# A change to a kernel

A Trainium2 kernel in Tile for eight cores. Each change is traced through the code before it is run; then its result is given, and at the end why.

## The inputs

From the reference program:

~~~python
kernel_name = 'mk_adj_resnorm_d1_adj_r2_68ea5c'
_drawn_inputs = setup_float32
def setup_float32(seed: int=0):
    np.random.seed(seed)
    _w = jnp.asarray
    def _rec_inputs():
        import jax
        import jax.numpy as jnp
        _gk = jax.random.key(0)
        x = -0.0005207 + 1.001 * jax.random.normal(jax.random.fold_in(_gk, 1), (4096, 128), jnp.float32)
        _a = jax.random.bernoulli(jax.random.fold_in(_gk, 2), 0.000976562, (4096, 4096))
        _a = jnp.logical_or(_a, jnp.eye(4096, dtype=bool))
        _af = _a.astype(jnp.float32)
        adj = _af
        return (x, adj)
    x, adj = _rec_inputs()
    def _L0_gnn_setup():
        import jax, jax.numpy as jnp
        import numpy as np
        N = 4096
        D_IN = 128
        D_OUT = 128
        key = jax.random.key(0)
        k_x, k_a, k_w, k_bias = jax.random.split(key, 4)
        x = jax.random.normal(k_x, (N, D_IN), dtype=jnp.float32)
        A_shape = jax.random.randint(k_a, (N, N), 0, 2).astype(jnp.float32)
        A_shape = A_shape.at[jnp.arange(N), jnp.arange(N)].set(1.0)
        lim = 1.0 / np.sqrt(D_IN)
        W = jax.random.uniform(k_w, (D_OUT, D_IN), jnp.float32, -lim, lim)
        bias = jax.random.uniform(k_bias, (D_OUT,), jnp.float32, -lim, lim)
        b = jnp.ones((1,), dtype=jnp.float32)
        return {'x': x, 'A_shape': A_shape, 'W': W, 'bias': bias, 'b': b}
    _L0_gnn_all = _L0_gnn_setup()
    _L0_gnn_in = {k: v for k, v in _L0_gnn_all.items() if k in ('W', 'bias', 'b')}
    del _L0_gnn_all
    return {'x': x, 'adj': adj, 'L0_gnn_W': _L0_gnn_in['W'], 'L0_gnn_bias': _L0_gnn_in['bias'], 'L0_gnn_b': _L0_gnn_in['b']}
def setup_float32(seed=0):
    import zlib
    import numpy as np
    out = dict(_drawn_inputs(seed))
    spreads = {}
    factors = {}
    for name, (base, spread) in spreads.items():
        noise = np.random.default_rng([zlib.crc32(name.encode()), seed]).standard_normal(out[name].shape)
        drawn = base * np.exp(spread * noise) if base else spread * noise
        out[name] = jnp.asarray(drawn.astype(out[name].dtype))
    for name, factor in factors.items():
        out[name] = (out[name] * factor).astype(out[name].dtype)
    return out
def setup_inputs():
    return {k: jnp.asarray(v).astype(jnp.bfloat16) for k, v in setup_float32(0).items()}
~~~

## The kernel

This version passes the check below.

~~~python
from concourse import bass, mybir
import concourse.masks as masks
from concourse.libnrt import PhysicalAddress, get_dma_mask_from_physical, logical_to_physical_core_id
F32 = mybir.dt.float32
I32 = mybir.dt.int32
BF = mybir.dt.bfloat16
ACT = mybir.ActivationFunctionType
ALU = mybir.AluOpType
AX = mybir.AxisListType
N, D, P, B = 4096, 128, 128, 512
DW = D + 2
POOL, SP = mybir.EngineType.Pool, mybir.EngineType.SP
def input_shard_spec():
    return {}
def _route(arm, rank):
    base = arm.logical - arm.logical % 8
    pa = PhysicalAddress.from_phys(logical_to_physical_core_id(base + rank, arm.node_id_4), node_id=arm.node_id_4)
    return pa
def _mask(src, dst):
    return get_dma_mask_from_physical(src.phys, dst.phys)
ORDER = """
S0 at0 th0 xt2 at1 xe2 ex0 S1 th1 e2_0 e1_0 ex1 et0 S2 es0 at2 th2 e2_1 oj0 e1_1 xt3 ex2 S3 oc0 xe3 et1 th3 e1_2
av0 e2_2 at3 ex3 S4 es1 at4 th4 e2_3 et2 e1_3 oj1 ex4 es2 S5 oc1 X1 av1 th5 e1_4 et3 e2_4 oj2 ex5 es3 S6 oc2 at5 th6
et4 e1_5 xt4 ex6 S7 es4 oj3 xe4 th7 e2_6 at6 oc3 X2 av2 ex7 e1_6 S8 et6 th8 oj4 es6 av4 ex8 oc4 S9 av3 th9 at7 oj6
ex9 e1_7 av5 oc6 X3 W1 ra1 at8 at9 e1_8 av6 W2 ra2 e1_9 av7 av8 W3 ra3 av9
""".split()
STEPS = [(1, 0), (1, 1), (2, 0), (2, 1), (3, 0), (0, 0), (3, 1), (0, 1), (4, 0), (4, 1)]
LAST = {1: 1, 2: 3, 3: 6}
def kernel(tc, ins, outs):
    nc = tc.nc
    x, adj, W, bias, b = ins["x"], ins["adj"], ins["L0_gnn_W"], ins["L0_gnn_bias"], ins["L0_gnn_b"]
    out = outs[0]
    pid = nc.sync.partition_id()
    off = [nc.sync.snap(((pid + k) % 8) * B) for k in range(5)]
    with (
        tc.sbuf_pool(name="const", bufs=1) as cp,
        tc.sbuf_pool(name="work", bufs=4) as wp,
        tc.psum_pool(name="ps_s", bufs=1) as ps_s,
        tc.psum_pool(name="ps_a", bufs=2) as ps_a,
        tc.psum_pool(name="ps_e", bufs=1) as ps_e,
        tc.psum_pool(name="ps_o", bufs=1) as ps_o,
        tc.manual_schedule(engines={mybir.EngineType.PE, mybir.EngineType.Activation, mybir.EngineType.DVE,
                                    mybir.EngineType.Pool, mybir.EngineType.SP}),
    ):
        bb = cp.tile([P, 1], BF, name="bb")
        wt = cp.tile([P, D], BF, name="wt")
        bias_r = cp.tile([1, D], BF, name="bias_r")
        ones_r = cp.tile([1, P], BF, name="ones_r")
        xN = cp.tile([P, 4, DW], BF, name="xN")
        xI = cp.tile([P, 4, D], BF, name="xI")
        xq = {k: cp.tile([P, 4, D], BF, name=f"xq{k}") for k in (1, 2)}
        x1 = {k: cp.tile([P, 4, DW], BF, name=f"x1_{k}") for k in (1, 2, 3, 4)}
        x1[0] = xN
        aIJ = {k: cp.tile([P, 4, B], BF, name=f"aij{k}") for k in range(5)}
        aJI = {k: cp.tile([P, 4, B], BF, name=f"aji{k}") for k in (1, 2, 3)}
        eps = cp.tile([P, 1], F32, name="eps")
        warm = cp.tile([P, B], BF, name="warm")
        idf = cp.tile([P, P], F32, name="idf")
        idb = cp.tile([P, P], BF, name="idb")
        bs = cp.tile([P, 1], F32, name="bs")
        def rows(k):
            return x[bass.ds(off[k], B), :].rearrange("(p t) d -> p t d", t=4)
        def load_ij(k):
            nc.sync.dma_start(
                out=aIJ[k][:],
                in_=adj[bass.ds(off[0], B), bass.ds(off[k], B)].rearrange("(t p) j -> p t j", p=P))
        def load_ji(k):
            nc.sync.dma_start(
                out=aJI[k][:],
                in_=adj[bass.ds(off[k], B), bass.ds(off[0], B)].rearrange("(p t) j -> p t j", t=4))
        nc.scalar.preload_act_table(ACT.Sqrt)
        nc.scalar.dma_start(out=bb[:], in_=b[:].partition_broadcast(P))
        nc.gpsimd.memset(warm[:], 0.0)
        nc.gpsimd.memset(xN[:, :, D:DW], 1.0)
        for k in (1, 2, 3, 4):
            nc.gpsimd.memset(x1[k][:, :, D:DW], 1.0)
        nc.gpsimd.memset(eps[:], 1e-5)
        nc.gpsimd.memset(ones_r[:], 1.0)
        nc.sync.dma_start(out=xN[:, :, 0:D], in_=x[bass.ds(off[0], B), :].rearrange("(t p) d -> p t d", p=P))
        nc.sync.dma_start(out=xq[1][:], in_=rows(1))
        nc.sync.dma_start(out=xq[2][:], in_=rows(2))
        load_ij(1)
        load_ji(1)
        nc.sync.dma_start(out=x1[1][:, :, 0:D], in_=rows(1))
        nc.sync.dma_start(out=x1[3][:, :, 0:D], in_=rows(3))
        load_ij(2)
        load_ji(2)
        nc.sync.dma_start(out=x1[2][:, :, 0:D], in_=rows(2))
        nc.sync.dma_start(out=x1[4][:, :, 0:D], in_=rows(4))
        load_ij(3)
        load_ji(3)
        load_ij(0)
        load_ij(4)
        nc.sync.dma_start(out=xI[:], in_=rows(0))
        nc.sync.dma_start(out=wt[:], in_=W[:, :])
        nc.sync.dma_start(out=bias_r[:], in_=bias[:].rearrange("(o d) -> o d", o=1))
        masks.make_identity(nc, idf[:])
        wps = ps_e.tile([P, B], F32, name="oj")
        for _ in range(9):
            nc.tensor.matmul(out=wps[:], lhsT=warm[:, 0:P], rhs=warm[:], start=True, stop=True)
        nc.vector.tensor_copy(out=idb[:], in_=idf[:])
        nc.vector.tensor_scalar(out=bs[:], in0=bb[:], scalar1=0.125, scalar2=None, op0=ALU.mult)
        ss = cp.tile([P, 12], F32, name="ss")
        nrm = cp.tile([P, 12], F32, name="nrm")
        rn = cp.tile([P, 12], F32, name="rn")
        junk = cp.tile([P, D], BF, name="junk")
        junk2 = cp.tile([P, D], BF, name="junk2")
        xnN = cp.tile([P, 4, D], BF, name="xnN")
        xnq = {k: cp.tile([P, 4, D], BF, name=f"xnq{k}") for k in (2, 3, 4)}
        xnT = {k: cp.tile([P, 4, P], BF, name=f"xnT{k}") for k in range(5)}
        ownT = cp.tile([P, 4, P], BF, name="ownT")
        def sq(src, c, eng):
            for t in ((0, 1) if eng == "a" else (2, 3)):
                if eng == "a":
                    nc.scalar.activation(out=junk[:], in_=src[:, t, 0:D], func=ACT.Square,
                                         accum_out=ss[:, c + t:c + t + 1])
                else:
                    nc.vector.scalar_tensor_tensor(out=junk2[:], in0=src[:, t, 0:D], scalar=1.0, in1=src[:, t, 0:D],
                                                   op0=ALU.mult, op1=ALU.mult, accum_out=ss[:, c + t:c + t + 1])
        sq(xN, 0, "a")
        sq(xN, 0, "v")
        nc.scalar.activation(out=nrm[:, 0:4], in_=ss[:, 0:4], func=ACT.Sqrt)
        sq(xq[1], 4, "a")
        sq(xq[1], 4, "v")
        pt1 = ps_a.tile([P, 4, P], BF, name="at")
        for t in range(4):
            nc.tensor.transpose(out=pt1[:, t], in_=xq[1][:, t], identity=idb[:])
        sq(xq[2], 8, "a")
        nc.vector.reciprocal(out=rn[:, 0:4], in_=nrm[:, 0:4])
        pt0 = ps_a.tile([P, 4, P], BF, name="at")
        for t in range(4):
            nc.vector.tensor_scalar(out=xnN[:, t], in0=xN[:, t, 0:D], scalar1=rn[:, t:t + 1], scalar2=None,
                                    op0=ALU.mult)
            nc.tensor.transpose(out=pt0[:, t], in_=xnN[:, t], identity=idb[:])
        nc.vector.tensor_scalar(out=ownT[:], in0=pt0[:], scalar1=bs[:, 0:1], scalar2=None, op0=ALU.mult)
        sq(xq[2], 8, "v")
        nc.scalar.activation(out=nrm[:, 4:12], in_=ss[:, 4:12], func=ACT.Sqrt)
        nc.scalar.preload_act_table_set("exp_and_others")
        nc.vector.tensor_copy(out=xnT[1][:], in_=pt1[:])
        nc.vector.reciprocal(out=rn[:, 4:12], in_=nrm[:, 4:12])
        nc.vector.tensor_copy(out=xnT[0][:], in_=pt0[:])
        for t in range(4):
            nc.vector.tensor_scalar(out=xnq[2][:, t], in0=xq[2][:, t], scalar1=rn[:, 8 + t:9 + t], scalar2=None,
                                    op0=ALU.mult)
        def prep(k):
            s2 = wp.tile([P, 4, D], F32, name="sq")
            sk = cp.tile([P, 4], F32, name=f"sk{k}")
            rk = cp.tile([P, 4], F32, name=f"rk{k}")
            t1 = cp.tile([P, 4], F32, name=f"t1{k}")
            xs = x1[k][:, :, 0:D]
            nc.gpsimd.tensor_tensor(out=s2[:], in0=xs, in1=xs, op=ALU.mult)
            w = D
            while w > 1:
                w //= 2
                o = s2[:, :, 0:w] if w > 1 else sk[:].unsqueeze(2)
                nc.gpsimd.tensor_tensor(out=o, in0=s2[:, :, 0:w], in1=s2[:, :, w:2 * w], op=ALU.add)
            nc.gpsimd.tensor_scalar(out=rk[:].bitcast(I32), in0=sk[:].bitcast(I32), scalar1=-0.5,
                                    scalar2=float(0x5F3759DF), op0=ALU.mult, op1=ALU.add)
            for _ in range(3):
                nc.gpsimd.tensor_tensor(out=t1[:], in0=rk[:], in1=rk[:], op=ALU.mult)
                nc.gpsimd.tensor_tensor(out=t1[:], in0=t1[:], in1=sk[:], op=ALU.mult)
                nc.gpsimd.tensor_scalar(out=t1[:], in0=t1[:], scalar1=-0.5, scalar2=1.5, op0=ALU.mult, op1=ALU.add)
                nc.gpsimd.tensor_tensor(out=rk[:], in0=rk[:], in1=t1[:], op=ALU.mult)
            nc.gpsimd.tensor_tensor(out=xnq[k][:], in0=xs, in1=rk[:].unsqueeze(2).to_broadcast([P, 4, D]),
                                    op=ALU.mult)
        prep(3)
        prep(4)
        acc = [ps_o.tile([P, 2, DW], F32, name=f"acc{a}") for a in range(2)]
        send = {k: cp.tile([P, 4, DW], BF, name=f"send{k}") for k in (1, 2, 3)}
        recv = {k: cp.tile([P, 4, DW], BF, name=f"recv{k}") for k in (1, 2, 3)}
        first = [True, True]
        def accumulate(it, lhsT, rhs):
            a = it // 2
            nc.tensor.matmul(out=acc[a][:, it % 2], lhsT=lhsT, rhs=rhs, start=first[a], stop=True,
                             skip_group_check=True)
            first[a] = False
        T = {}
        def op_S(n):
            k, half = STEPS[n]
            T["s", n] = s = ps_s.tile([P, 2, B], F32, name="s")
            for h in range(2):
                nc.tensor.matmul(out=s[:, h], lhsT=xnT[k][:, 2 * half + h],
                                 rhs=ownT[:].rearrange("p t q -> p (t q)"), start=True, stop=True)
        def op_th(n):
            k, half = STEPS[n]
            s = T.pop(("s", n))
            T["tt", n] = tt = wp.tile([P, 2, B], F32, name="tt")
            if k == 1:
                for h in range(2):
                    c = 4 + 2 * half + h
                    nc.scalar.activation(out=tt[:, h], in_=s[:, h], func=ACT.Tanh, scale=rn[:, c:c + 1])
            else:
                nc.scalar.activation(out=tt[:], in_=s[:], func=ACT.Tanh)
        def op_ex(n):
            tt = T.pop(("tt", n))
            T["g", n] = g = wp.tile([P, 2, B], BF, name="g")
            nc.scalar.activation(out=g[:], in_=tt[:], func=ACT.Exp, scale=8.0)
        def op_at(n):
            k, half = STEPS[n]
            T["at", n] = at = ps_a.tile([P, 2, 4, P], BF, name="at")
            for h in range(2):
                jt = 2 * half + h
                for it in range(4):
                    src = aIJ[k][:, it, jt * P:(jt + 1) * P] if k == 0 else \
                        aIJ[k][:, it].rearrange("p (q t) -> p t q", t=4)[:, jt]
                    nc.tensor.transpose(out=at[:, h, it], in_=src, identity=idb[:])
        def op_e1_(n):
            at = T.pop(("at", n))
            T["e1", n] = e1 = wp.tile([P, 2, B], BF, name="e1")
            nc.vector.tensor_tensor(out=e1[:], in0=T["g", n][:], in1=at[:].rearrange("p h t q -> p h (t q)"),
                                    op=ALU.mult)
        def op_av(n):
            k, half = STEPS[n]
            e1 = T.pop(("e1", n))
            for pr in range(2):
                for h in range(2):
                    ev = e1[:, h].rearrange("p (q t) -> p t q", t=4)
                    for it in (2 * pr, 2 * pr + 1):
                        accumulate(it, ev[:, it], x1[k][:, 2 * half + h])
        def op_e2_(n):
            k, half = STEPS[n]
            T["e2", n] = e2 = wp.tile([P, 2, B], BF, name="e2")
            nc.vector.tensor_tensor(out=e2[:], in0=T["g", n][:], in1=aJI[k][:, 2 * half:2 * half + 2], op=ALU.mult)
        def op_et(n):
            e2 = T.pop(("e2", n))
            T["et", n] = et = ps_e.tile([P, 2, 4, P], BF, name="et")
            for h in range(2):
                for it in range(4):
                    nc.tensor.transpose(out=et[:, h, it], in_=e2[:, h, it * P:(it + 1) * P], identity=idb[:])
        def op_es(n):
            et = T.pop(("et", n))
            T["ets", n] = ets = wp.tile([P, 2, 4, P], BF, name="ets")
            nc.vector.tensor_copy(out=ets[:].rearrange("p h t q -> p (h t q)").bitcast(F32),
                                  in_=et[:].rearrange("p h t q -> p (h t q)").bitcast(F32))
        def op_oj(n):
            ets = T.pop(("ets", n))
            T["oj", n] = oj = ps_e.tile([P, 2, DW], F32, name="oj")
            for h in range(2):
                for it in range(4):
                    nc.tensor.matmul(out=oj[:, h], lhsT=ets[:, h, it], rhs=xN[:, it],
                                     start=(h == 0 and it == 0), stop=True, skip_group_check=True)
        def op_oc(n):
            k, half = STEPS[n]
            nc.vector.tensor_copy(out=send[k][:, 2 * half:2 * half + 2], in_=T.pop(("oj", n))[:])
        def op_xt(k):
            T["xt", k] = pt = ps_a.tile([P, 4, P], BF, name="at")
            for q in range(4):
                nc.tensor.transpose(out=pt[:, q], in_=xnq[k][:, q], identity=idb[:])
        def op_xe(k):
            nc.vector.tensor_copy(out=xnT[k][:], in_=T.pop(("xt", k))[:])
        every = cp.tile([P, 2, 8, 2 * D], BF, name="every")
        mine = cp.tile([P, 2, 2 * D], BF, name="mine")
        outv = out.rearrange("(r p t) d -> p r (t d)", r=8, t=4)
        cc_cm = tc.collective(replica_groups=[list(range(8))],
                              shared_outs=[recv[1][:], recv[2][:], recv[3][:], every[:, 0], every[:, 1]], sems=5)
        with cc_cm as cc:
            def op_X(k):
                for arm in tc.SwitchCoreId([POOL], n=128):
                    dst = _route(arm, (arm.logical % 8 + k) % 8)
                    cc.remote_dma(recv[k][:], send[k][:], remote_sem=cc.sems[k - 1], pid=dst.pnc,
                                  routing_id=dst.rid, dma_engine_mask=_mask(arm.pa, dst))
            def op_W(k):
                for arm in tc.SwitchCoreId([POOL], n=128):
                    src = _route(arm, (arm.logical % 8 - k) % 8)
                    cc.wait_inc(cc.sems[k - 1], _mask(src, arm.pa).bit_count(), acquire=[recv[k][:]])
            def op_ra(k):
                for it in range(4):
                    accumulate(it, idb[:], recv[k][:, it])
            fns = dict(S=op_S, th=op_th, ex=op_ex, at=op_at, e1_=op_e1_, av=op_av, e2_=op_e2_, et=op_et, es=op_es,
                       oj=op_oj, oc=op_oc, xt=op_xt, xe=op_xe, X=op_X, W=op_W, ra=op_ra)
            for tok in ORDER:
                cut = -1
                fns[tok[:cut]](int(tok[cut:]))
            nc.scalar.preload_act_table(ACT.Sqrt)
            wp_ = ps_a.tile([P, P], BF, name="at")
            nc.tensor.transpose(out=wp_[:], in_=wt[:], identity=idb[:])
            wT = cp.tile([P, D], BF, name="wT")
            nc.scalar.copy(out=wT[:], in_=wp_[:])
            y = ps_s.tile([P, 2, B], F32, name="s")
            rs = cp.tile([P, 2, 2], F32, name="rs")
            st = cp.tile([P, 4, 6], F32, name="st")
            mv = cp.tile([P, 4, 2], F32, name="mv")
            sd = cp.tile([P, 2, 2], F32, name="sd")
            rstd = cp.tile([P, 2, 2], F32, name="rstd")
            for a in range(2):
                for q in range(2):
                    nc.tensor.matmul(out=y[:, a, q * D:(q + 1) * D], lhsT=idb[:], rhs=xI[:, 2 * a + q],
                                     start=(q == 0), stop=True, skip_group_check=True)
                    nc.tensor.matmul(out=y[:, a, q * D:(q + 1) * D], lhsT=ones_r[:], rhs=bias_r[:],
                                     start=False, stop=True, skip_group_check=True)
            us, ups = [], []
            for a in range(2):
                nc.vector.reciprocal(out=rs[:, a], in_=acc[a][:, :, D])
                u = wp.tile([P, 2, D], BF, name="u")
                nc.vector.tensor_tensor(out=u[:], in0=acc[a][:, :, 0:D],
                                        in1=rs[:, a].unsqueeze(2).to_broadcast([P, 2, D]), op=ALU.mult)
                up = ps_a.tile([P, 2, P], BF, name="at")
                for q in range(2):
                    nc.tensor.transpose(out=up[:, q], in_=u[:, q], identity=idb[:])
                uT = wp.tile([P, 2, P], BF, name="uT")
                nc.scalar.copy(out=uT[:], in_=up[:])
                for q in range(2):
                    nc.tensor.matmul(out=y[:, a, q * D:(q + 1) * D], lhsT=uT[:, q], rhs=wT[:], start=False,
                                     stop=True, skip_group_check=True)
            for a in range(2):
                for q in range(2):
                    t = 2 * a + q
                    nc.vector.bn_stats(out=st[:, t], in_=y[:, a, q * D:(q + 1) * D])
                    nc.vector.bn_aggr(out=mv[:, t], in_=st[:, t])
                nc.scalar.activation(out=sd[:, a], in_=mv[:, 2 * a:2 * a + 2, 1], func=ACT.Sqrt, bias=eps[:])
                nc.vector.reciprocal(out=rstd[:, a], in_=sd[:, a])
                for q in range(2):
                    t = 2 * a + q
                    nc.vector.tensor_scalar(out=mine[:, a, q * D:(q + 1) * D], in0=y[:, a, q * D:(q + 1) * D],
                                            scalar1=mv[:, t, 0:1], scalar2=rstd[:, a, q:q + 1],
                                            op0=ALU.subtract, op1=ALU.mult)
                for arm in tc.SwitchCoreId([POOL, SP], n=128):
                    rk = arm.logical % 8
                    if rk:
                        dst = _route(arm, 0)
                        cc.remote_dma(every[:, a, rk], mine[:, a], remote_sem=cc.sems[3 + a],
                                      pid=dst.pnc, routing_id=dst.rid, dma_engine_mask=_mask(arm.pa, dst))
                    else:
                        tot = sum(_mask(_route(arm, s), arm.pa).bit_count() for s in range(1, 8))
                        cc.wait_inc(cc.sems[3 + a], tot, acquire=[every[:, a]])
                        c0 = slice(a * 2 * D, (a + 1) * 2 * D)
                        nc.sync.dma_start(out=outv[:, 0, c0], in_=mine[:, a])
                        nc.sync.dma_start(out=outv[:, 1:8, c0], in_=every[:, a, 1:8])
~~~

## The check

Each version is built for the chip and then run in the instruction-level simulator with its race detector on. The run must end, and the outputs must be finite and agree with the reference within bounds. A version can fail by a data race, a semaphore race, a deadlock, NaN or inf, wrong values, a read of memory that it has not written, or a refusal by the build. The simulator fills memory that was never written with NaN and refuses most reads of bytes that still belong to an earlier tile. Tile gives a tile its slot at its first write; tiles of one tag take their slots in the order in which the code first writes them, while other ready work may be reordered; a deadlock over slots is found when the kernel is built.

## Change 1, to the kernel above

~~~diff
--- before.py
+++ after.py
@@ -19,13 +19,12 @@
 def _mask(src, dst):
     return get_dma_mask_from_physical(src.phys, dst.phys)
 ORDER = """
-S0 at0 th0 xt2 at1 xe2 ex0 S1 th1 e2_0 e1_0 ex1 et0 S2 es0 at2 th2 e2_1 oj0 e1_1 xt3 ex2 S3 oc0 xe3 et1 th3 e1_2
-av0 e2_2 at3 ex3 S4 es1 at4 th4 e2_3 et2 e1_3 oj1 ex4 es2 S5 oc1 X1 av1 th5 e1_4 et3 e2_4 oj2 ex5 es3 S6 oc2 at5 th6
-et4 e1_5 xt4 ex6 S7 es4 oj3 xe4 th7 e2_6 at6 oc3 X2 av2 ex7 e1_6 S8 et6 th8 oj4 es6 av4 ex8 oc4 S9 av3 th9 at7 oj6
-ex9 e1_7 av5 oc6 X3 W1 ra1 at8 at9 e1_8 av6 W2 ra2 e1_9 av7 av8 W3 ra3 av9
+S0 at0 at1 th0 xt2 ex0 S1 xe2 th1 e2_0 e1_0 et0 ex1 S2 es0 av0 th2 e1_1 oj0 e2_1 at2 ex2 oc0 S3 et1 e2_2 th3 av1 es1
+xt3 ex3 xt4 e1_2 et2 xe3 oj1 e2_3 S4 es2 av2 th4 oc1 et3 xe4 X1 oj2 ex4 es3 S5 oc2 at4 e2_4 th5 oj3 e1_4 et4 ex5 oc3
+S6 es4 X2 av4 th6 e2_5 oj4 W1 ra1 ex6 oc4 et5 S7 es5 at3 th7 oj5 e1_3 W2 ra2 ex7 S8 oc5 av3 X3 th8 at5 at6 ex8 e1_5
+S9 e1_6 av5 th9 at7 av6 ex9 e1_7 W3 ra3 at8 av7 e1_8 at9 av8 e1_9 yp0 av9
 """.split()
-STEPS = [(1, 0), (1, 1), (2, 0), (2, 1), (3, 0), (0, 0), (3, 1), (0, 1), (4, 0), (4, 1)]
-LAST = {1: 1, 2: 3, 3: 6}
+STEPS = [(1, 0), (1, 1), (2, 0), (2, 1), (3, 0), (3, 1), (4, 0), (4, 1), (0, 0), (0, 1)]
 def kernel(tc, ins, outs):
     nc = tc.nc
     x, adj, W, bias, b = ins["x"], ins["adj"], ins["L0_gnn_W"], ins["L0_gnn_bias"], ins["L0_gnn_b"]
@@ -48,7 +47,7 @@
         ones_r = cp.tile([1, P], BF, name="ones_r")
         xN = cp.tile([P, 4, DW], BF, name="xN")
         xI = cp.tile([P, 4, D], BF, name="xI")
-        xq = {k: cp.tile([P, 4, D], BF, name=f"xq{k}") for k in (1, 2)}
+        xq = {k: cp.tile([P, 4, D], BF, name=f"xq{k}") for k in (1, 2, 3, 4)}
         x1 = {k: cp.tile([P, 4, DW], BF, name=f"x1_{k}") for k in (1, 2, 3, 4)}
         x1[0] = xN
         aIJ = {k: cp.tile([P, 4, B], BF, name=f"aij{k}") for k in range(5)}
@@ -76,95 +75,99 @@
             nc.gpsimd.memset(x1[k][:, :, D:DW], 1.0)
         nc.gpsimd.memset(eps[:], 1e-5)
         nc.gpsimd.memset(ones_r[:], 1.0)
-        nc.sync.dma_start(out=xN[:, :, 0:D], in_=x[bass.ds(off[0], B), :].rearrange("(t p) d -> p t d", p=P))
+        def load_x1(k):
+            nc.sync.dma_start(out=x1[k][:, :, 0:D], in_=rows(k))
+        nc.sync.dma_start(out=xI[:], in_=rows(0))
         nc.sync.dma_start(out=xq[1][:], in_=rows(1))
         nc.sync.dma_start(out=xq[2][:], in_=rows(2))
         load_ij(1)
+        nc.sync.dma_start(out=xq[3][:], in_=rows(3))
+        nc.sync.dma_start(out=xq[4][:], in_=rows(4))
         load_ji(1)
-        nc.sync.dma_start(out=x1[1][:, :, 0:D], in_=rows(1))
-        nc.sync.dma_start(out=x1[3][:, :, 0:D], in_=rows(3))
+        load_x1(1)
         load_ij(2)
+        nc.sync.dma_start(out=xN[:, :, 0:D], in_=x[bass.ds(off[0], B), :].rearrange("(t p) d -> p t d", p=P))
         load_ji(2)
-        nc.sync.dma_start(out=x1[2][:, :, 0:D], in_=rows(2))
-        nc.sync.dma_start(out=x1[4][:, :, 0:D], in_=rows(4))
+        load_x1(2)
         load_ij(3)
         load_ji(3)
+        load_x1(3)
+        load_ij(4)
         load_ij(0)
-        load_ij(4)
-        nc.sync.dma_start(out=xI[:], in_=rows(0))
+        load_x1(4)
         nc.sync.dma_start(out=wt[:], in_=W[:, :])
         nc.sync.dma_start(out=bias_r[:], in_=bias[:].rearrange("(o d) -> o d", o=1))
         masks.make_identity(nc, idf[:])
-        wps = ps_e.tile([P, B], F32, name="oj")
-        for _ in range(9):
-            nc.tensor.matmul(out=wps[:], lhsT=warm[:, 0:P], rhs=warm[:], start=True, stop=True)
+        def warm_up(n):
+            wps = ps_e.tile([P, B], F32, name="oj")
+            for _ in range(n):
+                nc.tensor.matmul(out=wps[:], lhsT=warm[:, 0:P], rhs=warm[:], start=True, stop=True)
+        warm_up(8)
         nc.vector.tensor_copy(out=idb[:], in_=idf[:])
         nc.vector.tensor_scalar(out=bs[:], in0=bb[:], scalar1=0.125, scalar2=None, op0=ALU.mult)
-        ss = cp.tile([P, 12], F32, name="ss")
+        ss = cp.tile([P, 20], F32, name="ss")
         nrm = cp.tile([P, 12], F32, name="nrm")
-        rn = cp.tile([P, 12], F32, name="rn")
+        rn = cp.tile([P, 20], F32, name="rn")
+        nt = cp.tile([P, 8], F32, name="nt")
         junk = cp.tile([P, D], BF, name="junk")
-        junk2 = cp.tile([P, D], BF, name="junk2")
-        xnN = cp.tile([P, 4, D], BF, name="xnN")
+        junk2 = cp.tile([P, 12, D], BF, name="junk2")
+        xnI = cp.tile([P, 4, D], BF, name="xnI")
         xnq = {k: cp.tile([P, 4, D], BF, name=f"xnq{k}") for k in (2, 3, 4)}
-        xnT = {k: cp.tile([P, 4, P], BF, name=f"xnT{k}") for k in range(5)}
-        ownT = cp.tile([P, 4, P], BF, name="ownT")
-        def sq(src, c, eng):
-            for t in ((0, 1) if eng == "a" else (2, 3)):
-                if eng == "a":
-                    nc.scalar.activation(out=junk[:], in_=src[:, t, 0:D], func=ACT.Square,
-                                         accum_out=ss[:, c + t:c + t + 1])
-                else:
-                    nc.vector.scalar_tensor_tensor(out=junk2[:], in0=src[:, t, 0:D], scalar=1.0, in1=src[:, t, 0:D],
-                                                   op0=ALU.mult, op1=ALU.mult, accum_out=ss[:, c + t:c + t + 1])
-        sq(xN, 0, "a")
-        sq(xN, 0, "v")
+        xnT = {k: cp.tile([P, 5, P], BF, name=f"xnT{k}") for k in range(5)}
+        ownT = cp.tile([P, B], BF, name="ownT")
+        wT = xnT[4][:, 4]
+        def sq_act(src, c, t):
+            nc.scalar.activation(out=junk[:], in_=src[:, t], func=ACT.Square, accum_out=ss[:, c + t:c + t + 1])
+        def sq_dve(src, c, t):
+            nc.vector.scalar_tensor_tensor(out=junk2[:, (c + t) % 12], in0=src[:, t], scalar=1.0, in1=src[:, t],
+                                           op0=ALU.mult, op1=ALU.mult, accum_out=ss[:, c + t:c + t + 1])
+        def normalise(k, eng):
+            for t in range(4):
+                c = 4 * k + t
+                eng.tensor_scalar(out=xnq[k][:, t], in0=xq[k][:, t], scalar1=rn[:, c:c + 1], scalar2=None,
+                                  op0=ALU.mult)
+        for t in (0, 1):
+            sq_act(xI, 0, t)
+            sq_dve(xI, 0, 2 + t)
         nc.scalar.activation(out=nrm[:, 0:4], in_=ss[:, 0:4], func=ACT.Sqrt)
-        sq(xq[1], 4, "a")
-        sq(xq[1], 4, "v")
+        for t in (0, 1):
+            sq_act(xq[1], 4, t)
+            sq_dve(xq[1], 4, 2 + t)
         pt1 = ps_a.tile([P, 4, P], BF, name="at")
         for t in range(4):
             nc.tensor.transpose(out=pt1[:, t], in_=xq[1][:, t], identity=idb[:])
-        sq(xq[2], 8, "a")
+        warm_up(1)
+        for t in range(4):
+            sq_act(xq[2], 8, t)
         nc.vector.reciprocal(out=rn[:, 0:4], in_=nrm[:, 0:4])
         pt0 = ps_a.tile([P, 4, P], BF, name="at")
         for t in range(4):
-            nc.vector.tensor_scalar(out=xnN[:, t], in0=xN[:, t, 0:D], scalar1=rn[:, t:t + 1], scalar2=None,
-                                    op0=ALU.mult)
-            nc.tensor.transpose(out=pt0[:, t], in_=xnN[:, t], identity=idb[:])
-        nc.vector.tensor_scalar(out=ownT[:], in0=pt0[:], scalar1=bs[:, 0:1], scalar2=None, op0=ALU.mult)
-        sq(xq[2], 8, "v")
+            nc.vector.tensor_scalar(out=xnI[:, t], in0=xI[:, t], scalar1=rn[:, t:t + 1], scalar2=None, op0=ALU.mult)
+            nc.tensor.transpose(out=pt0[:, t], in_=xnI[:, t], identity=idb[:])
+        nc.vector.tensor_copy(out=xnT[1][:, 0:4], in_=pt1[:])
+        nc.vector.tensor_scalar(out=ownT[:].rearrange("p (q t) -> p t q", t=4), in0=pt0[:], scalar1=bs[:, 0:1],
+                                scalar2=None, op0=ALU.mult)
+        warm_up(2)
         nc.scalar.activation(out=nrm[:, 4:12], in_=ss[:, 4:12], func=ACT.Sqrt)
         nc.scalar.preload_act_table_set("exp_and_others")
-        nc.vector.tensor_copy(out=xnT[1][:], in_=pt1[:])
         nc.vector.reciprocal(out=rn[:, 4:12], in_=nrm[:, 4:12])
-        nc.vector.tensor_copy(out=xnT[0][:], in_=pt0[:])
-        for t in range(4):
-            nc.vector.tensor_scalar(out=xnq[2][:, t], in0=xq[2][:, t], scalar1=rn[:, 8 + t:9 + t], scalar2=None,
-                                    op0=ALU.mult)
-        def prep(k):
-            s2 = wp.tile([P, 4, D], F32, name="sq")
-            sk = cp.tile([P, 4], F32, name=f"sk{k}")
-            rk = cp.tile([P, 4], F32, name=f"rk{k}")
-            t1 = cp.tile([P, 4], F32, name=f"t1{k}")
-            xs = x1[k][:, :, 0:D]
-            nc.gpsimd.tensor_tensor(out=s2[:], in0=xs, in1=xs, op=ALU.mult)
-            w = D
-            while w > 1:
-                w //= 2
-                o = s2[:, :, 0:w] if w > 1 else sk[:].unsqueeze(2)
-                nc.gpsimd.tensor_tensor(out=o, in0=s2[:, :, 0:w], in1=s2[:, :, w:2 * w], op=ALU.add)
-            nc.gpsimd.tensor_scalar(out=rk[:].bitcast(I32), in0=sk[:].bitcast(I32), scalar1=-0.5,
-                                    scalar2=float(0x5F3759DF), op0=ALU.mult, op1=ALU.add)
-            for _ in range(3):
-                nc.gpsimd.tensor_tensor(out=t1[:], in0=rk[:], in1=rk[:], op=ALU.mult)
-                nc.gpsimd.tensor_tensor(out=t1[:], in0=t1[:], in1=sk[:], op=ALU.mult)
-                nc.gpsimd.tensor_scalar(out=t1[:], in0=t1[:], scalar1=-0.5, scalar2=1.5, op0=ALU.mult, op1=ALU.add)
-                nc.gpsimd.tensor_tensor(out=rk[:], in0=rk[:], in1=t1[:], op=ALU.mult)
-            nc.gpsimd.tensor_tensor(out=xnq[k][:], in0=xs, in1=rk[:].unsqueeze(2).to_broadcast([P, 4, D]),
-                                    op=ALU.mult)
-        prep(3)
-        prep(4)
+        normalise(2, nc.vector)
+        for k in (3, 4):
+            for t in range(4):
+                sq_dve(xq[k], 4 * k, t)
+        nc.vector.tensor_copy(out=xnT[0][:, 0:4].rearrange("p a j -> p (a j)").rearrange("p (q t) -> p t q", t=4),
+                              in_=pt0[:])
+        rs_, sv = rn[:, 12:20], ss[:, 12:20]
+        nc.gpsimd.tensor_scalar(out=rs_.bitcast(I32), in0=sv.bitcast(I32), scalar1=-0.5, scalar2=float(0x5F3759DF),
+                                op0=ALU.mult, op1=ALU.add)
+        for _ in range(3):
+            nc.gpsimd.tensor_tensor(out=nt[:], in0=rs_, in1=rs_, op=ALU.mult)
+            nc.gpsimd.tensor_tensor(out=nt[:], in0=nt[:], in1=sv, op=ALU.mult)
+            nc.gpsimd.tensor_scalar(out=nt[:], in0=nt[:], scalar1=-0.5, scalar2=1.5, op0=ALU.mult, op1=ALU.add)
+            nc.gpsimd.tensor_tensor(out=rs_, in0=rs_, in1=nt[:], op=ALU.mult)
+        for k in (3, 4):
+            nc.gpsimd.tensor_tensor(out=xnq[k][:], in0=xq[k][:],
+                                    in1=rn[:, 4 * k:4 * k + 4].unsqueeze(2).to_broadcast([P, 4, D]), op=ALU.mult)
         acc = [ps_o.tile([P, 2, DW], F32, name=f"acc{a}") for a in range(2)]
         send = {k: cp.tile([P, 4, DW], BF, name=f"send{k}") for k in (1, 2, 3)}
         recv = {k: cp.tile([P, 4, DW], BF, name=f"recv{k}") for k in (1, 2, 3)}
@@ -180,7 +183,7 @@
             T["s", n] = s = ps_s.tile([P, 2, B], F32, name="s")
             for h in range(2):
                 nc.tensor.matmul(out=s[:, h], lhsT=xnT[k][:, 2 * half + h],
-                                 rhs=ownT[:].rearrange("p t q -> p (t q)"), start=True, stop=True)
+                                 rhs=ownT[:], start=True, stop=True)
         def op_th(n):
             k, half = STEPS[n]
             s = T.pop(("s", n))
@@ -243,11 +246,23 @@
             k, half = STEPS[n]
             nc.vector.tensor_copy(out=send[k][:, 2 * half:2 * half + 2], in_=T.pop(("oj", n))[:])
         def op_xt(k):
-            T["xt", k] = pt = ps_a.tile([P, 4, P], BF, name="at")
+            T["xt", k] = pt = ps_a.tile([P, 5, P], BF, name="at")
             for q in range(4):
                 nc.tensor.transpose(out=pt[:, q], in_=xnq[k][:, q], identity=idb[:])
+            if k == 4:
+                nc.tensor.transpose(out=pt[:, 4], in_=wt[:], identity=idb[:])
         def op_xe(k):
-            nc.vector.tensor_copy(out=xnT[k][:], in_=T.pop(("xt", k))[:])
+            n = 5 if k == 4 else 4
+            nc.vector.tensor_copy(out=xnT[k][:, 0:n], in_=T.pop(("xt", k))[:, 0:n])
+        y = []
+        def op_yp(_):
+            for a in range(2):
+                y.append(ps_e.tile([P, 2, D], F32, name=("et", "oj")[a]))
+                for q in range(2):
+                    nc.tensor.matmul(out=y[a][:, q], lhsT=idb[:], rhs=xI[:, 2 * a + q],
+                                     start=(q == 0), stop=True, skip_group_check=True)
+                    nc.tensor.matmul(out=y[a][:, q], lhsT=ones_r[:], rhs=bias_r[:],
+                                     start=False, stop=True, skip_group_check=True)
         every = cp.tile([P, 2, 8, 2 * D], BF, name="every")
         mine = cp.tile([P, 2, 2 * D], BF, name="mine")
         outv = out.rearrange("(r p t) d -> p r (t d)", r=8, t=4)
@@ -267,53 +282,41 @@
                 for it in range(4):
                     accumulate(it, idb[:], recv[k][:, it])
             fns = dict(S=op_S, th=op_th, ex=op_ex, at=op_at, e1_=op_e1_, av=op_av, e2_=op_e2_, et=op_et, es=op_es,
-                       oj=op_oj, oc=op_oc, xt=op_xt, xe=op_xe, X=op_X, W=op_W, ra=op_ra)
+                       oj=op_oj, oc=op_oc, xt=op_xt, xe=op_xe, X=op_X, W=op_W, ra=op_ra,
+                       yp=op_yp)
             for tok in ORDER:
                 cut = -1
                 fns[tok[:cut]](int(tok[cut:]))
             nc.scalar.preload_act_table(ACT.Sqrt)
-            wp_ = ps_a.tile([P, P], BF, name="at")
-            nc.tensor.transpose(out=wp_[:], in_=wt[:], identity=idb[:])
-            wT = cp.tile([P, D], BF, name="wT")
-            nc.scalar.copy(out=wT[:], in_=wp_[:])
-            y = ps_s.tile([P, 2, B], F32, name="s")
             rs = cp.tile([P, 2, 2], F32, name="rs")
             st = cp.tile([P, 4, 6], F32, name="st")
             mv = cp.tile([P, 4, 2], F32, name="mv")
             sd = cp.tile([P, 2, 2], F32, name="sd")
             rstd = cp.tile([P, 2, 2], F32, name="rstd")
-            for a in range(2):
-                for q in range(2):
-                    nc.tensor.matmul(out=y[:, a, q * D:(q + 1) * D], lhsT=idb[:], rhs=xI[:, 2 * a + q],
-                                     start=(q == 0), stop=True, skip_group_check=True)
-                    nc.tensor.matmul(out=y[:, a, q * D:(q + 1) * D], lhsT=ones_r[:], rhs=bias_r[:],
-                                     start=False, stop=True, skip_group_check=True)
-            us, ups = [], []
+            nb = cp.tile([P, 2, 1], F32, name="nb")
+            u = [wp.tile([P, 2, D], BF, name="u") for _ in range(2)]
+            uT = [wp.tile([P, 2, P], BF, name="uT") for _ in range(2)]
             for a in range(2):
                 nc.vector.reciprocal(out=rs[:, a], in_=acc[a][:, :, D])
-                u = wp.tile([P, 2, D], BF, name="u")
-                nc.vector.tensor_tensor(out=u[:], in0=acc[a][:, :, 0:D],
-                                        in1=rs[:, a].unsqueeze(2).to_broadcast([P, 2, D]), op=ALU.mult)
+            nc.vector.tensor_tensor(out=u[0][:], in0=acc[0][:, :, 0:D],
+                                    in1=rs[:, 0].unsqueeze(2).to_broadcast([P, 2, D]), op=ALU.mult)
+            for q in range(2):
+                nc.scalar.activation(out=u[1][:, q], in_=acc[1][:, q, 0:D], func=ACT.Copy, scale=rs[:, 1, q:q + 1])
+            for a in range(2):
                 up = ps_a.tile([P, 2, P], BF, name="at")
                 for q in range(2):
-                    nc.tensor.transpose(out=up[:, q], in_=u[:, q], identity=idb[:])
-                uT = wp.tile([P, 2, P], BF, name="uT")
-                nc.scalar.copy(out=uT[:], in_=up[:])
-                for q in range(2):
-                    nc.tensor.matmul(out=y[:, a, q * D:(q + 1) * D], lhsT=uT[:, q], rhs=wT[:], start=False,
+                    nc.tensor.transpose(out=up[:, q], in_=u[a][:, q], identity=idb[:])
+                nc.vector.tensor_copy(out=uT[a][:], in_=up[:])
+                for q in range(2):
+                    nc.tensor.matmul(out=y[a][:, q], lhsT=uT[a][:, q], rhs=wT, start=False,
                                      stop=True, skip_group_check=True)
             for a in range(2):
                 for q in range(2):
-                    t = 2 * a + q
-                    nc.vector.bn_stats(out=st[:, t], in_=y[:, a, q * D:(q + 1) * D])
-                    nc.vector.bn_aggr(out=mv[:, t], in_=st[:, t])
+                    nc.vector.bn_stats(out=st[:, 2 * a + q], in_=y[a][:, q])
+                for q in range(2):
+                    nc.vector.bn_aggr(out=mv[:, 2 * a + q], in_=st[:, 2 * a + q])
                 nc.scalar.activation(out=sd[:, a], in_=mv[:, 2 * a:2 * a + 2, 1], func=ACT.Sqrt, bias=eps[:])
-                nc.vector.reciprocal(out=rstd[:, a], in_=sd[:, a])
-                for q in range(2):
-                    t = 2 * a + q
-                    nc.vector.tensor_scalar(out=mine[:, a, q * D:(q + 1) * D], in0=y[:, a, q * D:(q + 1) * D],
-                                            scalar1=mv[:, t, 0:1], scalar2=rstd[:, a, q:q + 1],
-                                            op0=ALU.subtract, op1=ALU.mult)
+            def ship(a):
                 for arm in tc.SwitchCoreId([POOL, SP], n=128):
                     rk = arm.logical % 8
                     if rk:
@@ -326,3 +329,12 @@
                         c0 = slice(a * 2 * D, (a + 1) * 2 * D)
                         nc.sync.dma_start(out=outv[:, 0, c0], in_=mine[:, a])
                         nc.sync.dma_start(out=outv[:, 1:8, c0], in_=every[:, a, 1:8])
+            for a in range(2):
+                nc.vector.reciprocal(out=rstd[:, a], in_=sd[:, a])
+                nc.vector.scalar_tensor_tensor(out=nb[:, a], in0=mv[:, 2 * a + 1, 0:1], scalar=-1.0,
+                                               in1=rstd[:, a, 1:2], op0=ALU.mult, op1=ALU.mult)
+                nc.vector.tensor_scalar(out=mine[:, a, 0:D], in0=y[a][:, 0], scalar1=mv[:, 2 * a, 0:1],
+                                        scalar2=rstd[:, a, 0:1], op0=ALU.subtract, op1=ALU.mult)
+                nc.scalar.activation(out=mine[:, a, D:2 * D], in_=y[a][:, 1], func=ACT.Identity,
+                                     bias=nb[:, a], scale=rstd[:, a, 1:2])
+                ship(a)
~~~

### Trace

1. Hunks in order.
 - ORDER and STEPS: new token order; steps 5–9 are now (3,1), (4,0), (4,1), (0,0), (0,1). LAST is removed.
 - xq gains k=3,4. Load order changes, xI first.
 - Warm-up becomes a function on tag "oj" of ps_e.
 - ss and rn widen to 20 columns; nt is new; junk2 becomes [P,12,D]; xnI replaces xnN; xnT becomes [P,5,P]; ownT becomes [P,B]; wT is a view of xnT[4][:,4].
 - prep is replaced by DVE squares plus a Pool Newton iteration.
 - op_xt/op_xe carry wt as a fifth block for k=4, on tag "at".
 - op_yp puts y in ps_e tags "et" and "oj".
 - Tail: nb, u and uT lists, ACT scaling, ship(a).
 - Pools: no hunk touches them. ps_a stays `bufs=2`, ps_s, ps_e, ps_o stay `bufs=1`.

2. PSUM space. "s" is 2·512·4 = 4096 B, two banks. "at" is at most 2·4·128·2 = 2048 B, one bank times two slots; [P,5,P] BF is 1280 B and fits. "et" and "oj" are one bank each, acc0 and acc1 one each. The sum is 2+2+2+2 = 8 banks, the full amount the Trainium skill gives in its PSUM page. No ninth bank exists, and "at" has exactly two slots.

3. Row layout. Is ownT still in natural order? xI comes from `rows(0)`, "(p t)", so pt0[:, t, q] is row 4q+t; the output view `"p (q t) -> p t q"` writes it at column 4q+t. Natural order holds, which agrees with aIJ loaded "(t p)" and with ets against xN. xnT[0][:,0:4] is written through the same view, so block jt holds rows jt·128+p, matching xN used as x1[0] and the contiguous slice for k == 0 in op_at. The mapping is consistent.

4. rn columns. `rs_, sv = rn[:, 12:20], ss[:, 12:20]`; k=3 squares write ss 12..15, k=4 write 16..19, and the Pool multiply reads `4 * k:4 * k + 4`. rn 8..11 for normalise(2) comes from nrm 4:12, whose ss columns 4..11 are filled by xq[1] (both engines) and xq[2] (ACT, four). Every column is written first. All Pool operands are SBUF.

5. Sends. k=1 is steps 0,1, with oc0 and oc1 before X1; k=2 is steps 2,3, with oc2 and oc3 before X2; k=3 is steps 4,5, with oc4 and oc5 before X3. Pool order is X1 X2 W1 W2 X3 W3; each W(k) waits for a peer's X(k), which stands earlier on every core. No cycle among cores follows from these.

6. Now the "at" slots. First writes in code order: pt1, pt0, at0, at1, xt2, at2, xt3, xt4, at4, ... At most two may be live.
 - pt1 and pt0 take both slots. Readers of pt1: `tensor_copy(out=xnT[1][:, 0:4], in_=pt1[:])`. Readers of pt0: the ownT scaling and the xnT[0] copy. All are DVE work before ORDER.
 - at0 takes the slot pt1 frees; at1 takes the slot pt0 frees.
 - xt2 is third in ORDER: `S0 at0 at1 th0 xt2 ex0 S1 xe2 th1 e2_0 e1_0`. It needs at0 or at1 to be released.

7. What releases them? The sole reader of at(n) is op_e1_: `in1=at[:].rearrange(...)`. So at0 is free after e1_0 and at1 after e1_1, both DVE. DVE order from the tokens is xe2, e2_0, e1_0, then es0, e1_1. The first is `nc.vector.tensor_copy(out=xnT[k][:, 0:n], in_=T.pop(("xt", k))[:, 0:n])` with k=2, which reads what xt2 transposes into PSUM.
 The chain: xt2 (PE) needs a slot, so e1_0; e1_0 stands behind xe2 on DVE; xe2 needs xt2. That is a closed cycle.

8. Could DVE take e1_0 ahead of xe2? Its inputs do not depend on xt2: g0 comes from S0, th0, ex0, and at0 is written. A reorder would break the cycle. But the body runs under `tc.manual_schedule(engines={PE, Activation, DVE, Pool, SP})`, which names DVE and PE; by its name the engine order is the written one. The internals of manual_schedule are not printed, so this rests on the name and the engine list. The Trainium skill's PSUM page also states that the VectorE queue is strict FIFO, so once emitted in that order no hardware reordering helps.

9. Comparison with the old order as a count: `S0 at0 th0 xt2 at1 xe2 ... e2_0 e1_0`. There at0 and xt2 took the two slots, at1 waited for at0's e1_0 or xt2's xe2, and xe2 needed only xt2, already issued before at1. No cycle. Moving at1 ahead of xt2 is precisely what closes it.

10. Later places. at2 takes a slot after e1_1 in the text; xt3 takes the other. `xt3 ex3 xt4 e1_2 et2 xe3`: xt4 waits for at2, so e1_2, which precedes xe3 on DVE and needs only ex2 and at2; this would resolve. at5, at6 follow e1_3; e1_5 frees at5 before at7. Only xt2 jams.

11. yp0: the "et" slot last held et5, read by es5; "oj" last held oj5, read by oc5. Both are earlier in the text, so y gets its banks. Within each bank, only the q=0 first matmul has start=True; q=1 finds cleared bits and overwrites, then accumulates, as the PSUM page describes. wT is written by xe4 into xnT[4][:,4] long before use.

12. Tail operands. `activation(... func=ACT.Identity, bias=nb[:, a], scale=rstd[:, a, 1:2])` takes [P,1] operands. nb = -mean·rstd, so Identity gives (y−mean)·rstd, correct. mine is fully written before ship(a). Nothing fails there.

13. Weighing. Values, layouts, sends and space close. The two-slot "at" tag with xt2 placed behind at0 and at1, while xe2 precedes e1_0 and e1_1 on DVE, makes a wait cycle that does not depend on timing, provided the manual order is kept. The forecast is a deadlock over slots, found at build. The residual doubt is whether the scheduler may lift e1_0 over xe2.

Verdict before the run: it deadlocks (chance of passing: 8 in 100).

### Result

The version deadlocked.

~~~text
concourse.bass_interp.DeadlockException: Deadlock detected!
Tile at_307 (needed by I-308, InstMatmult from kernel.py::251) is waiting for a slot of tag 'at' (without tag= or offset=, a tile's tag is its name) of pool 'ps_a' (bufs=2); all of that tag's slots are held by at_286, at_295.
If the tiles on a line above must be live at the same time, raise bufs= for their tag or give some of them another tag.
Core 0, ins I-309, InstMatmult from kernel.py::251 deadlocked waiting for instruction I-308, InstMatmult from kernel.py::251 to start in instruction I-309
Core 0, ins I-310, InstMatmult from kernel.py::251 deadlocked waiting for instruction I-309, InstMatmult from kernel.py::251 to start in instruction I-310
Core 0, ins I-315, InstMatmult from kernel.py::185 deadlocked waiting for instruction I-311, InstMatmult from kernel.py::251 to start in instruction I-315
Core 0, ins I-316, InstMatmult from kernel.py::185 deadlocked waiting for instruction I-315, InstMatmult from kernel.py::185 to start in instruction I-316
Core 0, ins I-317, InstTensorCopy from kernel.py::256 deadlocked waiting for instruction I-309, InstMatmult from kernel.py::251 to complete in instruction I-317
Core 0, ins I-317, InstTensorCopy from kernel.py::256 deadlocked waiting for instruction I-311, InstMatmult from kernels/t
~~~

## Trying a fix

Step 7 found it. at_307 is xt2's tile, needed by transpose I-308; holders at_286 and at_295 are at0 and at1. I-317 is xe2's copy, waiting on the transposes, ahead of e1_0. Moving at1 behind xe2 lets xe2 free a slot.

~~~diff
--- before.py
+++ after.py
@@ -20,5 +20,5 @@
     return get_dma_mask_from_physical(src.phys, dst.phys)
 ORDER = """
-S0 at0 at1 th0 xt2 ex0 S1 xe2 th1 e2_0 e1_0 et0 ex1 S2 es0 av0 th2 e1_1 oj0 e2_1 at2 ex2 oc0 S3 et1 e2_2 th3 av1 es1
+S0 at0 th0 xt2 ex0 S1 xe2 at1 th1 e2_0 e1_0 et0 ex1 S2 es0 av0 th2 e1_1 oj0 e2_1 at2 ex2 oc0 S3 et1 e2_2 th3 av1 es1
 xt3 ex3 xt4 e1_2 et2 xe3 oj1 e2_3 S4 es2 av2 th4 oc1 et3 xe4 X1 oj2 ex4 es3 S5 oc2 at4 e2_4 th5 oj3 e1_4 et4 ex5 oc3
 S6 es4 X2 av4 th6 e2_5 oj4 W1 ra1 ex6 oc4 et5 S7 es5 at3 th7 oj5 e1_3 W2 ra2 ex7 S8 oc5 av3 X3 th8 at5 at6 ex8 e1_5
~~~

Only at0 and xt2 hold the two slots until xe2 frees one, and at1 still precedes e1_1. At xt4, e1_2 frees at2 without needing xt4. The other at tiles find a free slot in text order, as do s, et, oj, g and e1. Tile count and space are unchanged. The remaining risk is a second fault hidden by the deadlock, such as a refused operand or a race in the rewritten head or tail. Chance of passing: 86 in 100.

The patched version passed the check.

The run confirms that with `at1` behind `xe2` the build ends and the check passes; the patched version was not run on a chip. The patch cures the fault for the check. It gives up the early start of the transposes of `at1`, which now follow `S1`; no other part of the change is lost. The wait of `xt4` on `e1_2`, which stands ahead of `xe3`, resolved and needs no mend.

## Why change 1 failed

The rule is that a tile of a full tag waits for the last use of a tile already there, here its last reader, and that use must be able to run first. It comes from `bufs=2` on `ps_a` and from the order that `tc.manual_schedule` keeps on each engine. Before the change, `xt2` came ahead of `at1` and took the second slot, so `xe2` needed nothing that stood behind it.

On a chip. The build stops while the instructions are being ordered, so no program exists and nothing reaches a chip.

The trace in hindsight. The forecast was right. Steps 7 and 9 decided it and hold.

Step 5 is false in "each W(k) waits for a peer's X(k)" as an item of Pool's order: `cc.wait_inc` here has no `block_collective`, so it executes nothing and itself holds no engine; later accesses to `recv[k]`, the `ra` matmuls, wait. Its finding of no cycle stands.

Step 6 is false in "xt2 is third in ORDER": it is the fifth token, and the third of those that write an "at" tile.

Step 8 rested on the name of `manual_schedule`; the result settles that doubt, since nothing lifted `e1_0` over `xe2`. Step 10's later slots had no run in the failing build; the patched version keeps those tokens and passed, which bears out that they resolve.

To carry over. When a reordered token list under a manual schedule puts a further first write on a tag whose slots are all live, check that some reader which frees a slot can run before the new tile is written: it must not stand, on its own engine, behind a reader of the new tile, nor need anything that stands behind the new tile's first write.
